# A change to a kernel

A Trainium2 kernel in raw Bass. Each change is traced through the code before it is run; then its result is given, and at the end why.

## The inputs

The reference program's inputs, by name, type and shape:

~~~text
x: float32 [2, 256, 512]
ctx_4096: float32 [2, 512, 512]
L0_attn_norm_w: float32 [512]
L0_attn_in_proj_w: float32 [18560, 512]
L0_attn_conv_w: float32 [10240, 4]
L0_attn_conv_b: float32 [10240]
L0_attn_dt_bias: float32 [128]
L0_attn_A_log: float32 [128]
L0_attn_Dp: float32 [128]
L0_attn_gnorm_w: float32 [8192]
L0_attn_out_proj_w: float32 [512, 8192]
L0_xattn_x1_scale: float32 [1]
L0_xattn_x1_zp: float32 [1]
L0_xattn_x2_scale: float32 [1]
L0_xattn_x2_zp: float32 [1]
L0_ffn_up: float32 [16, 32, 128]
L0_ffn_down: float32 [16, 128, 32]
L0_ffn_perm: int32 [512]
~~~

## The kernel

This version passes the check below. Parts that the changes do not touch are left out, as marked.

~~~python
from contextlib import ExitStack
import concourse.bass as bass
from concourse import mybir
F32 = mybir.dt.float32
F32R = mybir.dt.float32r
BF16 = mybir.dt.bfloat16
I32 = mybir.dt.int32
ALU = mybir.AluOpType
ACT = mybir.ActivationFunctionType
P = 128
BATCH, SEQ, D = 2, 256, 512
TOK = BATCH * SEQ
TT = TOK // P
DK = D // P
GROUPS, HEADS, HD = 8, 128, 64
# ... lines 16 to 18 left out
CT = GC // P
STEPS = GROUPS * CT
TAPS = 4
PAR = TAPS + 1
NIN = 2 + 2 * CT
# ... lines 24 to 28 left out
W_RING, RAW_RING = 6, 6
WO_RING, RAWO_RING = 4, 2
E_RING = 4
# ... lines 32 to 37 stand in the diff
    if isinstance(value, int) and value <= 0:
        return
    eng.wait_ge(sem, value)
def is_first(n):
    return isinstance(n, int) and n == 0
def is_last(n):
    return isinstance(n, int) and n == GROUPS - 1
# ... lines 45 to 83 left out
def lagged(n, t, lag):
    return (n, t - lag) if t >= lag else (n - 1, t - lag + CT)
def decoder_layer(nc, x, ctx_in, w_in, w_dt, w_out, conv_first, conv_par, norm_w, dt_bias, a_log, d_skip,
                  gnorm, quant, up, down, perm, perm_by_part, out):
    acs_dram = nc.dram_tensor("acs_rows", [HEADS, 3, BATCH, P], F32, kind="Internal").ap()
    with ExitStack() as ctx:
        def sb(name, shape, dt=F32):
            return ctx.enter_context(nc.sbuf_tensor(name, shape, dt))
        def psum(name, shape):
            return ctx.enter_context(nc.psum_tensor(name, shape, F32))
        def sem(name):
            return ctx.enter_context(nc.semaphore(name))
        res = sb("res", [P, TT, D])
        h_hi = sb("h_hi", [P, DK, TOK], F32R)
        h_lo = sb("h_lo", [P, DK, TOK], F32R)
        raw = sb("raw", [P, RAW_RING, DK * P])
        w_hi = sb("w_hi", [P, W_RING, DK * P], F32R)
        w_lo = sb("w_lo", [P, W_RING, DK * P], F32R)
        rawo = sb("rawo", [P, RAWO_RING, D])
        wo_hi = sb("wo_hi", [P, WO_RING, D], F32R)
        wo_lo = sb("wo_lo", [P, WO_RING, D], F32R)
        hid = sb("hid", [P, 4, TOK])
        gate = sb("gate", [P, 4, TOK])
        bc = sb("bc", [P, 2, TOK])
# ... lines 108 to 119 left out
        ones = sb("ones", [P, 1])
# ... lines 121 to 136 left out
        mv = sb("mv", [P, TT, 2])
        rstd = sb("rstd", [P, TT])
# ... lines 139 to 141 left out
        qs = sb("qs", [P, 4])
        qd = sb("qd", [P, 8])
        qa = sb("qa", [P, TT])
        qb = sb("qb", [P, TT])
        rowq = sb("rowq", [P, TT])
        ones_b = sb("ones_b", [P, P], BF16)
        perm_row = sb("perm_row", [P, D])
        iota_row = sb("iota_row", [P, D])
        perm_col_i = sb("perm_col_i", [P, DK], I32)
# ... lines 151 to 156 stand in the diff
        ps_y = psum("ps_y", [P, 512])
        ps_t = psum("ps_t", [P, 512])
        s_x = [sem(f"x_loaded{t}") for t in range(TT)]
# ... lines 160 to 164 left out
        s_ctx = [sem(f"context_loaded{i}") for i in range(2)]
        s_hi = sem("w_hi_done")
        s_lo = sem("w_lo_done")
        s_ohi = sem("wo_hi_done")
        s_olo = sem("wo_lo_done")
        s_in = sem("in_ready")
# ... lines 171 to 195 left out
        s_ou = sem("wo_used")
        s_oin = sem("out_half_ready")
        s_of = sem("out_added")
# ... lines 199 to 219 left out
        s_dtw = sem("dt_weights_split")
        s_perm = sem("perm_loaded")
        s_pk = sem("perm_kept")
# ... lines 223 to 236 stand in the diff
        s_x1 = sem("norm_scaled")
        s_q1 = sem("norm_quantised")
# ... lines 239 to 244 stand in the diff
        s_px = sem("row_terms_added")
        s_f = sem("features")
        s_ft = sem("features_turned")
        s_fhi = sem("features_hi")
        s_flo = sem("features_lo")
        s_p = sem("features_permuted")
        s_phi = sem("permuted_hi")
        s_plo = sem("permuted_lo")
        s_up = sem("up_ready")
        s_gl = sem("gelu_done")
# ... lines 255 to 257 left out
        s_store = sem("out_tile_ready")
        s_out = sem("out_stored")
        e_flat = e[:, :, :, :, :, :].rearrange("p s h k b i -> p (s h k b i)").rearrange("p (a n) -> p a n", n=TOK)
        v = gate
        u_in = e_flat[:, 0:TT, :]
        sp_e, sp_w, sp_v, sp_a = (gate[:, i, :] for i in range(4))
        sp_c, sp_l = e_flat[:, 4, :], e_flat[:, 5, :]
        dt_h, acs = z[:, 0, :], z[:, 1, :]
        one_row, sp_r, r1 = sq[:, :], sqsum[:, :], e_flat[:, 6, :]
        perm_row_i = perm_row[:, :].bitcast(I32)
        wdt_raw = rawo[:, 0, :]
# ... lines 269 to 290 stand in the diff
            if tile[0] == "B0":
                return 16
            return (NIN // RAW_RING * 16) * place(n, tile)[0] + 16 * (ring_index(n, tile) // RAW_RING + 1)
# ... lines 294 to 308 left out
        def _(sp):
            def load_in(n, tile):
                j = tile_index(n, tile)
                wait(sp, s_lo, j - RAW_RING + 1)
                sp.dma_start(raw[:, w_slot(n, tile), :], w_in[bass.ds(j, 1), :, :].rearrange("a p c -> (a p) c"))\
                  .then_inc(s_raw[w_slot(n, tile)], 16)
            for t in range(TT):
                sp.dma_start(res[:, t, :], x[t * P:(t + 1) * P, :]).then_inc(s_x[t], 16)
            sp.dma_start(wdt_raw, w_dt).then_inc(s_wdt, 16)
# ... lines 318 to 321 left out
            for dst, src in loads:
                sp.dma_start(dst, src).then_inc(s_par, 16)
            def load_out(m, q):
                wait(sp, s_olo, CT * m + q - RAWO_RING + 1)
                sp.dma_start(rawo[:, q % RAWO_RING, :], w_out[bass.ds(CT * m + q, 1), :, :]
                             .rearrange("a p c -> (a p) c")).then_inc(s_rawo[q % RAWO_RING], 16)
            def load_rows(m, q):
                u = CT * m + q
                wait(sp, s_y, u - E_RING + 1)
# ... lines 331 to 333 left out
            def load_context(c):
                wait(sp, s_q2, c - 1)
                sp.dma_start(craw[:, c % 2, :], ctx_in[c // DK, (c % DK) * P:(c % DK + 1) * P, :])\
                  .then_inc(s_ctx[c % 2], 16)
            def store_acs():
                sp.wait_ge(s_dtv, 3)
                for k in range(3):
                    sp.dma_start(acs_dram[:, k, :, :], acs.rearrange("p (b c i) -> p c b i", b=BATCH, c=2)
                                 [:, min(k, 1), :, :]).then_inc(s_acs, 16)
                sp.wait_ge(s_acs, 16 * 3)
                sp.wait_ge(s_res, TT)
            def step(n, t):
                if t + 1 < CT and not (is_first(n) and t < 3):
                    load_rows(n, t + 1)
                if t + 1 == CT and not is_last(n):
# ... lines 349 to 356 stand in the diff
                    load_out(0, 1)
                if is_first(n) and t == 2:
                    store_acs()
                    for q in range(E_RING):
                        load_rows(0, q)
# ... lines 362 to 367 stand in the diff
                step(0, t)
            with sp.Fori(1, GROUPS - 1) as n:
                for t in range(CT):
                    step(n, t)
            sp.dma_start(perm_row_i, perm.partition_broadcast(P)).then_inc(s_perm, 16)
            sp.dma_start(perm_col_i[:, :], perm_by_part).then_inc(s_perm, 16)
# ... lines 374 to 388 stand in the diff
            pool.wait_ge(s_pp, 3)
            pool.affine_select(out=ident[:, :], in_=ident[:, :], compare_op=ALU.not_equal, fill=1.0, base=0,
# ... lines 391 to 396 left out
            pool.iota(iota_row[:, :], [[1, D]], base=0, channel_multiplier=0,
                      allow_small_or_imprecise_dtypes=True).then_inc(s_iota, 1)
            pool.iota(dcol[:, :], [[P, DK]], base=0, channel_multiplier=1,
                      allow_small_or_imprecise_dtypes=True).then_inc(s_iota, 1)
# ... lines 401 to 403 left out
            pool.tensor_tensor(wo_lo[:, dt_slot, :], wdt_raw, wo_hi[:, dt_slot, :].bitcast(F32),
                               ALU.subtract).then_inc(s_dtw, 1)
            def split(j, slot):
                pool.wait_ge(s_hi, j + 1)
                wait(pool, s_in, j - W_RING + 1)
                pool.tensor_tensor(w_lo[:, slot, :], raw[:, slot, :], w_hi[:, slot, :].bitcast(F32),
                                   ALU.subtract).then_inc(s_lo, 1)
            def split_in(n, tile):
                split(tile_index(n, tile), w_slot(n, tile))
            def split_out(m, q):
                u = CT * m + q
                pool.wait_ge(s_ohi, u + 1)
                wait(pool, s_ou, u - WO_RING + 1)
                pool.tensor_tensor(wo_lo[:, q % WO_RING, :], rawo[:, q % RAWO_RING, :],
                                   wo_hi[:, q % WO_RING, :].bitcast(F32), ALU.subtract).then_inc(s_olo, 1)
# ... lines 419 to 445 left out
            def step(n, t):
                tiles = following(n, t)
                lead = is_first(n) and t < 4
# ... lines 449 to 489 left out
            last_m = GROUPS - 1
            decays_off(last_m, CT - 2)
            add_square(last_m, CT - 3)
            split_out(last_m, CT - 2)
# ... lines 494 to 509 stand in the diff
                act.wait_ge(s_raw[slot], loaded)
                wait(act, s_in, j - W_RING + 1)
                act.activation(w_hi[:, slot, :], raw[:, slot, :], ACT.Copy).then_inc(s_hi, 1)
            def cast_in(n, tile):
                cast(tile_index(n, tile), w_slot(n, tile), raw_count(n, tile))
            def cast_out(m, q):
                act.wait_ge(s_rawo[q % RAWO_RING], (CT // RAWO_RING * 16) * m + 16 * (q // RAWO_RING + 1))
                wait(act, s_ou, CT * m + q - WO_RING + 1)
                act.activation(wo_hi[:, q % WO_RING, :], rawo[:, q % RAWO_RING, :], ACT.Copy).then_inc(s_ohi, 1)
            def tap0(n, tile):
                act.wait_ge(s_in, tile_index(n, tile) + 1)
                if tile == ("h", 0):
                    act.wait_ge(s_curc, n + 1)
                if tile[0] == "h":
                    wait(act, s_z1, CT * n + tile[1] - 3)
                else:
                    act.wait_ge(s_sc, 2 * n + 2)
                at = param_slot(tile) * PAR
                act.activation(conv_dst(tile), in_bank(n, tile), ACT.Identity, scale=curc[:, at + 3:at + 4],
                               bias=curc[:, at + 4:at + 5]).then_inc(s_tap0, 1)
            def tanh_of(c, order, dst):
                act.wait_ge(s_taps, c + 1)
                wait(act, s_conv, c - 1)
                act.activation(th[:, order % 2, :], dst, ACT.Tanh, scale=0.5).then_inc(s_cth, 1)
            def conv_tanh(n, tile):
                tanh_of(conv_index(n, tile), conv_order(n, tile), conv_dst(tile))
            def tap0_first(tile):
                act.wait_ge(s_in, tile_index(0, tile) + 1)
                par, at = conv_par_of(tile)
                act.activation(conv_dst(tile), in_bank(0, tile), ACT.Identity, scale=par[:, at + 3:at + 4],
                               bias=par[:, at + 4:at + 5]).then_inc(s_tap0, 1)
            def gate_tanh(m, q):
                act.wait_ge(s_in, tile_index(m, ("g", q)) + 1)
                wait(act, s_gate, CT * m + q)
                act.activation(gth[:, :], in_bank(m, ("g", q)), ACT.Tanh, scale=0.5).then_inc(s_gth, 1)
            def exps(m, q):
                u = CT * m + q
                act.wait_ge(s_msk, u + 1)
                if q == 0:
                    act.wait_ge(s_curg, 2 * m + 2)
                for late in (0, 1):
                    for hh in range(2):
                        for b in range(BATCH):
                            h = 2 * q + hh
                            a = e[:, q % E_RING, hh, 2, b, :] if late else e[:, q % E_RING, hh, 0:2, b, :]
                            last = act.activation(a, a, ACT.Exp, bias=nag[:, 2 * b + late, h:h + 1])
                    last.then_inc(s_exp, 1)
            def z_high_and_square(m, q):
                u = CT * m + q
                act.wait_ge(s_z, u + 1)
                wait(act, s_ou, u - 3)
                act.activation(z_hi[:, q % 4, :], z[:, q % 2, :], ACT.Copy,
                               scale=curs[:, CT + q:CT + q + 1]).then_inc(s_zhi, 1)
                if q == 0:
                    wait(act, s_ss, m)
# ... lines 565 to 570 stand in the diff
            def dt_log():
                act.wait_ge(s_dtv, 2)
# ... lines 573 to 575 left out
                act.activation(sp_r, sp_l, ACT.Exp, scale=-1.0).then_inc(s_dta, 1)
            def step(n, t):
                tiles = following(n, t)
                extra, earlier = extra_of(n, t), extra_of(n, t - 1)
                lead = is_first(n) and t < 4
                if not (is_first(n) and t < 2):
                    gate_tanh(*lagged(n, t, 2))
                for tile in tiles:
                    cast_in(*tile)
                if earlier:
# ... lines 586 to 591 stand in the diff
                if not lead:
                    exps(*lagged(n, t, 1))
# ... lines 594 to 610 left out
            act.activation(wo_hi[:, dt_slot, :], wdt_raw, ACT.Copy).then_inc(s_pa, 1)
# ... lines 612 to 615 left out
            for k in range(DK):
                act.activation(h_hi[:, k, :], ps_o[:, k, :], ACT.Copy, scale=nw[:, k:k + 1]).then_inc(s_nhi, 1)
# ... lines 618 to 626 left out
                for t in range(CT):
                    step(n, t)
# ... lines 629 to 670 stand in the diff
            def step_of(ins):
                chain[0] += 1
                ins.then_inc(s_v, 1)
                dve.wait_ge(s_v, chain[0])
            dve.memset(ones[:, :], 1.0)
            dve.memset(ones_b[:, :], 1.0)
            dve.memset(one_row, 1.0)
            for t in range(TT):
                dve.wait_ge(s_x[t], 16)
                dve.bn_stats(stats[:, t, :], res[:, t, :]).then_inc(s_v, 1)
            for t in range(TT):
                dve.wait_ge(s_v, t + 1)
                dve.bn_aggr(mv[:, t, :], stats[:, t, :]).then_inc(s_v, 1)
            chain[0] = 2 * TT
            dve.wait_ge(s_v, 2 * TT)
            dve.tensor_scalar(rstds[:, 0, :], mv[:, :, 1], EPS, None, ALU.add).then_inc(s_var, 1)
# ... lines 687 to 690 left out
            for t in range(TT):
                dve.tensor_scalar(v[:, t, :], res[:, t, :], mv[:, t, 0:1], rstds[:, 1, t:t + 1],
                                  ALU.subtract, ALU.mult).then_inc(s_nt, 1)
            for t in range(TT):
                dve.tensor_scalar(u_in[:, t, :], res[:, t, :], mv[:, t, 0:1], rstds[:, 0, t:t + 1],
                                  ALU.subtract, ALU.mult).then_inc(s_u, 1)
            dve.wait_ge(s_par, 16 * 8)
            for k in range(DK):
                dve.wait_ge(s_nhi, k + 1)
                dve.scalar_tensor_tensor(h_lo[:, k, :], ps_o[:, k, :], nw[:, k:k + 1],
                                         h_hi[:, k, :].bitcast(F32), ALU.mult, ALU.subtract).then_inc(s_nlo, 1)
# ... lines 702 to 724 left out
            def dt_keep():
                dve.wait_ge(s_dtt, 1)
                dve.tensor_scalar(naT[:, :, :], ps_t[:, :].rearrange("p (c h) -> p c h", c=TT), -1.0, None,
                                  ALU.mult).then_inc(s_dtT, 1)
                dve.wait_ge(s_dtt, 2)
                dve.tensor_scalar(dtT[:, :, :], ps_y[:, :].rearrange("p (c h) -> p c h", c=TT), 0.5, None,
                                  ALU.mult).then_inc(s_dtT, 1)
# ... lines 732 to 736 left out
            def quant_params():
# ... lines 738 to 741 left out
                dve.tensor_copy(perm_col[:, :], perm_col_i[:, :]).then_inc(s_pk, 1)
                for k in range(2):
# ... lines 744 to 763 stand in the diff
                    dve.wait_ge(s_pk, 2)
                    dve.wait_ge(s_in, LEAD + NIN * GROUPS - 1)
                dve.tensor_scalar(take[:, k, :], perm_row[:, :], dcol[:, k:k + 1], None, ALU.is_equal)\
                   .then_inc(s_tp, 1)
                dve.tensor_scalar(put[:, k, :], iota_row[:, :], perm_col[:, k:k + 1], None, ALU.is_equal)\
                   .then_inc(s_tp, 1)
            def taps_of(c, dst, bank, par, at):
# ... lines 771 to 780 left out
            def silu_of(c, order, dst):
                dve.wait_ge(s_cth, c + 1)
                dve.scalar_tensor_tensor(dst, th[:, order % 2, :], 1.0, dst, ALU.add, ALU.mult).then_inc(s_conv, 1)
# ... lines 784 to 791 left out
            def turned(m, q):
                u = CT * m + q
                dve.wait_ge(s_t, u + 1)
                wait(dve, s_y, u - 1)
# ... lines 796 to 810 left out
            def decays_diagonal(m, q):
                u = CT * m + q
                dve.wait_ge(s_exp, 2 * u + 2)
                if q == 0:
                    dve.wait_ge(s_gm, 2 * m + 2)
                a = e[:, q % E_RING, :, 0::2, :, :].rearrange("p h k b i -> p h k (b i)")
                g = gm[:, 0::2, :, :].rearrange("p k b i -> p k (b i)").unsqueeze(1)\
                    .broadcast_to([P, 2, 2, BATCH * P])
                dve.tensor_tensor(a, a, g, ALU.mult).then_inc(s_ma, 1)
# ... lines 820 to 858 left out
            def step(n, t):
                extra, earlier = extra_of(n, t), extra_of(n, t - 1)
                lead = is_first(n) and t < 4
# ... lines 862 to 907 left out
                if not lead:
                    z_low(*lagged(n, t, 2))
                if t == 1 and not is_first(n) or t == 2 and is_first(n):
# ... lines 911 to 918 stand in the diff
            skip_params()
            for t in range(CT):
# ... lines 921 to 923 left out
                    step(n, t)
            quant_params()
# ... lines 926 to 940 stand in the diff
                for t in tiles:
                    dve.bn_aggr(mv[:, t, :], stats[:, t, :]).then_inc(s_v, 1)
                chain[0] += 2
                dve.wait_ge(s_v, chain[0])
                two = slice(tiles[0], tiles[0] + 2)
                dve.tensor_scalar(rstd[:, two], mv[:, two, 1], EPS, None, ALU.add).then_inc(s_ev, 1)
            def statistics(t):
                dve.bn_stats(stats[:, t, :], res[:, t, :]).then_inc(s_v, 1)
                chain[0] += 1
            def quant_scales(tiles):
                two = slice(tiles[0], tiles[0] + 2)
                step_of(dve.tensor_scalar(qa[:, two], rstd[:, two], qd[:, 0:1], None, ALU.mult))
                step_of(dve.tensor_tensor(qb[:, two], mv[:, two, 0], qa[:, two], ALU.mult))
# ... lines 954 to 962 stand in the diff
                for t in pair:
                    add_output(t)
                dve.wait_ge(s_of, TT * last_m + pair[1] + 1)
                for t in pair:
                    statistics(t)
                if 2 in pair:
                    dve.wait_ge(s_ep, 1)
                    quant_scales((0, 1))
                variance(pair)
            round_norm(0)
            round_norm(1)
            dve.wait_ge(s_ep, 2)
# ... lines 975 to 1013 stand in the diff
                src = feature_bank(k)
                step_of(dve.tensor_copy(f_hi[:, k, :], src))
# ... lines 1016 to 1022 stand in the diff
                (lh, ll), (rh, rl) = lhs, rhs
                pe.matmul(dst, lh, rh, start=first, stop=False)
                pe.matmul(dst, lh, rl, start=False, stop=False)
                return pe.matmul(dst, ll, rh, start=False, stop=last)
# ... lines 1027 to 1041 left out
            pe.matmul(ps_t[:, 0:GROUPS * CT], sel[:, :], d2[:, :], start=True, stop=True).then_inc(s_skip, 1)
            def project_tile(j, slot, bank):
                pe.wait_ge(s_lo, j + 1)
# ... lines 1045 to 1048 left out
                last.then_inc(s_in, 1)
# ... lines 1050 to 1065 left out
            def project(n, tile):
                bank_taken_from(n, tile)
                project_tile(tile_index(n, tile), w_slot(n, tile), in_bank(n, tile))
# ... lines 1069 to 1086 left out
            def scores(n):
# ... lines 1088 to 1092 left out
                for b in range(BATCH):
                    at = b * SEQ
# ... lines 1095 to 1098 left out
                for b in range(BATCH):
                    at = b * SEQ + P
# ... lines 1101 to 1103 left out
            def outputs(m, q):
                u = CT * m + q
                pe.wait_ge(s_tf, u + 1)
                pe.wait_ge(s_ma, u + 1)
                pe.wait_ge(s_mb, u + 1)
                wait(pe, s_z1, u)
                if q == 0:
                    pe.wait_ge(s_gm, 2 * m + 2)
                for b in range(BATCH):
                    at = b * SEQ
                    for half_seq in range(2):
                        for hh in range(2):
                            rows_ = slice(HD * hh, HD * (hh + 1))
                            w = hdt[:, q % 2, 2 * b + half_seq, HD * hh:HD * (hh + 1)]
                            if half_seq == 0:
                                last = pe.matmul(ps_y[rows_, at:at + SEQ], w, e[:, q % E_RING, hh, 0:2, b, :],
                                                 start=True, stop=False, skip_group_check=True)
                            else:
                                last = pe.matmul(ps_y[rows_, at + P:at + SEQ], w, e[:, q % E_RING, hh, 2, b, :],
                                                 start=False, stop=True, skip_group_check=True)
                last.then_inc(s_y, 1)
# ... lines 1125 to 1131 left out
            def last_token_sums():
                pe.wait_ge(s_tf, STEPS)
                pe.wait_ge(s_sqs, (CT - 1) * GROUPS - 1)
                pe.wait_ge(s_sq, STEPS)
                for t in range(TT):
                    for part in (sqsum, sq):
                        last = pe.matmul(ps_t[:, t:t + 1], part[:, t * P:(t + 1) * P], ones[:, :],
                                         start=(part is sqsum), stop=(part is sq))
                last.then_inc(s_ss, 1)
            def out_tile(m, q):
                u = CT * m + q
                pe.wait_ge(s_zlo, u + 1)
                pe.wait_ge(s_olo, u + 1)
                if is_first(m) and q == 0:
                    pe.wait_ge(s_taps, conv_index(0, ("h", 2)) + 1)
                    pe.wait_ge(s_gate, 1)
                for t in range(TT):
                    cols = slice(t * P, (t + 1) * P)
                    if q == 0:
                        wait(pe, s_of, TT * m - TT + t + 1)
                    last = split3(out_bank(t), (z_hi[:, q % 4, cols], z_lo[:, q % 4, cols]),
                                  (wo_hi[:, q % WO_RING, :], wo_lo[:, q % WO_RING, :]), q == 0, q == CT - 1)
                    if is_last(m) and q == CT - 1 and t == 1:
                        last.then_inc(s_oin, 1)
                last.then_inc(s_ou, 1)
            def step(n, t):
                tiles = step_tiles(n, t)
                lead = is_first(n) and t < 4
# ... lines 1160 to 1162 left out
                if is_first(n) and t == 3:
                    turn(0, 0)
                    turn(0, 1)
                    outputs(0, 0)
                if not lead:
                    turn(*lagged(n, t, 1))
# ... lines 1169 to 1181 stand in the diff
                    turn(0, 2)
                    outputs(0, 1)
                    out_tile(0, 0)
            project_tile(0, 0, ps_in[:, 0, :])
# ... lines 1186 to 1190 left out
            for t in range(CT):
                step(GROUPS - 1, t)
            last_m = GROUPS - 1
# ... lines 1194 to 1283 stand in the diff
_INS = ["x", "ctx", "w_in", "w_dt", "w_out", "conv_first", "conv_par", "norm_w", "dt_bias", "a_log", "d_skip",
        "gnorm", "quant", "up", "down", "perm", "perm_by_part"]
def lay_out(np, i):
    w = np.asarray(i["L0_attn_in_proj_w"])
    bcn = GROUPS * P
    def tiles(rows):
        r = rows.reshape(-1, P, DK, P)
# ... lines 1291 to 1313 left out
    return {
        "x": np.asarray(i["x"]).reshape(TOK, D),
        "ctx": np.asarray(i["ctx_4096"]),
        "w_in": w_in, "w_dt": w_dt, "w_out": w_out, "conv_first": conv_first, "conv_par": conv_par,
        "norm_w": np.asarray(i["L0_attn_norm_w"]).reshape(DK, P).T,
        "dt_bias": np.asarray(i["L0_attn_dt_bias"]).reshape(HEADS, 1),
        "a_log": np.asarray(i["L0_attn_A_log"]).reshape(HEADS, 1),
# ... lines 1321 to 1328 stand in the diff
def kernel(**inputs):
    import numpy as np
# ... lines 1331 to 1333 left out
    laid = lay_out(np, inputs)
# ... lines 1335 to 1343 left out
~~~

## The check

Each version is built for the chip and then run in the instruction-level simulator with its race detector on. The run must end, and the outputs must be finite and agree with the reference within bounds. A version can fail by a data race, a semaphore race, a deadlock, NaN or inf, wrong values, a read of memory that it has not written, or a refusal by the build. The simulator fills memory that was never written with NaN and refuses most reads of bytes that still belong to an earlier tile.

## Change 1, to the kernel above

~~~diff
--- before.py
+++ after.py
@@ -32,6 +32,7 @@
 MASKED = -1e30
 CTX = 512
 FH, FD, FM = 16, 32, 128
+WARM_A, WARM_B = 18, 20
 MAGIC = 1.5 * 2.0 ** 23
 B_STEP, C_STEP = 4, 6
 def wait(eng, sem, value):
@@ -151,6 +152,8 @@
         perm_col = sb("perm_col", [P, DK])
         dcol = sb("dcol", [P, DK])
         craw = sb("craw", [P, 2, D])
+        offset = sb("offset", [P, 1])
+        negrow = sb("negrow", [1, P])
         q2 = sb("q2", [P, BATCH * DK, D], BF16)
         ps_in = psum("ps_in", [P, 2, 512])
         ps_o = psum("ps_o", [P, TT, 512])
@@ -223,14 +226,14 @@
         s_iota = sem("numbers_ready")
         s_qd = sem("quant_params")
         s_cs = sem("context_scaled")
-        s_cc = sem("context_clipped")
+        s_cc = sem("context_rounded")
         s_q2 = sem("context_quantised")
         s_ffw = sem("ffn_loaded")
         s_tp = sem("take_put_ready")
-        s_upz = sem("up_zeroed")
         s_uph = sem("up_hi_done")
         s_upl = sem("up_lo_done")
         s_cq = sem("q2_sums_ready")
+        s_cr = sem("q2_sums_kept")
         s_ev = sem("variance_ready")
         s_ep = sem("rstd_ready")
         s_aff = sem("quant_scales")
@@ -239,6 +242,7 @@
         s_q1t = sem("q1_turned")
         s_q1a = sem("q1T_kept_scalar")
         s_q1v = sem("q1T_kept_vector")
+        s_late = sem("residual_finished")
         s_rs = sem("q1_sums_ready")
         s_rq = sem("row_terms_ready")
         s_pr = sem("product_ready")
@@ -269,22 +273,24 @@
         dt_slot = WO_RING - 1
         e1 = e_flat[:, 0:TT, :]
         q1 = e_flat[:, 4:6, :].rearrange("p a n -> p (a n)").bitcast(BF16).rearrange("p (t d) -> p t d", t=TT)
-        q1T = e_flat[:, 6:8, :].rearrange("p a n -> p (a n)").bitcast(BF16).rearrange("p (k n) -> p k n", k=DK)
+        q1T = e_flat[:, 6:8, :].rearrange("p a n -> p (a n)").bitcast(BF16)\
+            .rearrange("p (b k n) -> p b k n", b=BATCH, k=DK)
         take = w_hi[:, 0:DK, :]
         put = w_lo[:, 0:DK, :]
-        up_raw = rawo[:, 0, :].rearrange("p (a m) -> p a m", a=DK)
-        up_hi, up_lo = (a[:, :, :].rearrange("p k (j m) -> p k j m", j=4) for a in (wo_hi, wo_lo))
-        down_sb = rawo[:, 1, :].rearrange("p (h d) -> p h d", h=FH)
+        up_raw = raw[:, 0, :].rearrange("p (k m) -> p k m", k=DK)
+        down_sb = raw[:, 1, :].rearrange("p (h d) -> p h d", h=FH)
+        up_hi, up_lo = (w[:, DK, :].rearrange("p (k m) -> p k m", k=DK) for w in (w_hi, w_lo))
+        colrow = craw[0:1, :, :]
         f_hi, f_lo = h_hi, h_lo
         p_hi, p_lo = z_hi, z_lo
-        gel = [gate[:, i, :] for i in range(4)] + [hid[:, i, :] for i in range(4)] + \
-            [e_flat[:, i, :] for i in range(4, 10)] + [bc[:, i, :] for i in range(2)]
+        gel = [gate[:, i:i + 2, :] for i in (0, 2)] + [hid[:, i:i + 2, :] for i in (0, 2)] + \
+            [e_flat[:, i:i + 2, :] for i in (4, 6, 8)] + [bc[:, :, :]]
         def out_bank(t):
             return ps_o[:, t, :]
         def feature_bank(k):
             return (ps_in[:, 0, :], ps_in[:, 1, :], ps_y[:, :], ps_t[:, :])[k]
-        def wide_bank(i):
-            return ps_o[:, i % 4, :]
+        def up_banks(i):
+            return ps_o[:, 2 * (i % 2):2 * (i % 2) + 2, :]
         def w_slot(n, tile):
             return ring_index(n, tile) % W_RING
         def raw_count(n, tile):
@@ -349,8 +355,6 @@
                     load_rows(n + 1, 0)
                 for tile in after_following(n, t):
                     load_in(*tile)
-                if is_last(n):
-                    load_context(t)
                 if is_first(n) and t == 1:
                     sp.wait_ge(s_dtw, 1)
                     load_out(0, 0)
@@ -362,6 +366,8 @@
                 if is_first(n) and t < 3:
                     return
                 load_out(*lagged(n, t, 1))
+                if is_last(n):
+                    load_context(t)
             for tile in step_tiles(0, 0) + step_tiles(0, 1):
                 load_in(*tile)
             for t in range(CT):
@@ -374,15 +380,16 @@
             for t in range(CT):
                 step(GROUPS - 1, t)
             load_out(GROUPS - 1, CT - 1)
-            sp.wait_ge(s_olo, STEPS)
-            sp.dma_start(up_raw, up).then_inc(s_ffw, 16)
-            sp.dma_start(down_sb, down).then_inc(s_ffw, 16)
+            sp.wait_ge(s_lo, NIN * GROUPS)
+            sp.dma_start(raw[:, 0, :], up).then_inc(s_ffw, 16)
+            sp.dma_start(raw[:, 1, :], down).then_inc(s_ffw, 16)
             for t in range(TT):
                 sp.wait_ge(s_store, t + 1)
                 sp.dma_start(out[t * P:(t + 1) * P, :], res[:, t, :]).then_inc(s_out, 16)
             sp.wait_ge(s_out, 16 * TT)
         @block.gpsimd
         def _(pool):
+            pool.memset(offset[:, :], -(MAGIC + 128.0))
             pool.memset(half[:, :, :], -0.5).then_inc(s_pp, 1)
             pool.memset(ident[:, :], 0.0).then_inc(s_pp, 1)
             pool.memset(sel[:, :], 1.0).then_inc(s_pp, 1)
@@ -494,16 +501,12 @@
             decays_off(last_m, CT - 1)
             split_out(last_m, CT - 1)
             add_square(last_m, CT - 2)
+            pool.wait_ge(s_uph, 1)
+            pool.tensor_tensor(up_lo, up_raw, up_hi.bitcast(F32), ALU.subtract).then_inc(s_upl, 1)
             group_rms(last_m)
             for k, tiles in enumerate((slice(0, 2), slice(2, 4), slice(0, 2), slice(2, 4))):
                 pool.wait_ge(s_ev, k + 1)
                 pool.tensor_tensor(rstd[:, tiles], rstd[:, tiles], half[:, 0, tiles], ALU.pow).then_inc(s_ep, 1)
-            pool.wait_ge(s_ep, 4)
-            for j in range(4):
-                r = slice(FD * j, FD * (j + 1))
-                pool.wait_ge(s_uph, j + 1)
-                pool.tensor_tensor(up_lo[r, :, j, :], up_raw[r, :, :], up_hi[r, :, j, :].bitcast(F32),
-                                   ALU.subtract).then_inc(s_upl, 1)
         @block.scalar
         def _(act):
             def cast(j, slot, loaded):
@@ -565,6 +568,14 @@
                 else:
                     wait(act, s_sqs, (CT - 1) * m + q - 1)
                 act.activation(sqsum[:, :] if q == 0 else sq[:, :], z[:, q % 2, :], ACT.Square).then_inc(s_sq, 1)
+            def context_scale(c):
+                act.wait_ge(s_ctx[c % 2], 16 * (c // 2 + 1))
+                act.wait_ge(s_qd, 1)
+                act.activation(craw[:, c % 2, :], craw[:, c % 2, :], ACT.Relu, scale=qd[:, 1:2], bias=qs[:, 3:4])\
+                   .then_inc(s_cs, 1)
+            def context_keep(c):
+                act.wait_ge(s_cc, c + 1)
+                act.activation(q2[:, c, :], craw[:, c % 2, :], ACT.Identity, bias=offset[:, :]).then_inc(s_q2, 1)
             def dt_exp():
                 act.wait_ge(s_dtv, 1)
                 act.activation(sp_e, sp_a, ACT.Exp, scale=-1.0).then_inc(s_dta, 1)
@@ -586,6 +597,10 @@
                     conv_tanh(n, earlier)
                 if not lead:
                     cast_out(*lagged(n, t, 2))
+                if is_last(n) and t >= 2:
+                    context_keep(t - 2)
+                if is_last(n) and t >= 1:
+                    context_scale(t - 1)
                 tap0(n, ("h", t))
                 if is_first(n) and t == 3:
                     exps(0, 1)
@@ -629,42 +644,46 @@
             for t in range(CT):
                 step(GROUPS - 1, t)
             last_m = GROUPS - 1
+            exps(last_m, CT - 1)
             gate_tanh(last_m, CT - 2)
-            exps(last_m, CT - 1)
+            context_scale(CT - 1)
+            context_keep(CT - 2)
             cast_out(last_m, CT - 2)
             z_high_and_square(last_m, CT - 2)
             cast_out(last_m, CT - 1)
+            context_keep(CT - 1)
             gate_tanh(last_m, CT - 1)
+            act.wait_ge(s_ffw, 32)
+            act.wait_ge(s_in, NIN * GROUPS)
+            act.activation(up_hi, up_raw, ACT.Copy).then_inc(s_uph, 1)
             z_high_and_square(last_m, CT - 1)
             act.preload_act_table(ACT.Gelu)
-            for t in range(TT):
+            def norm_scale(t):
                 act.wait_ge(s_aff, t // 2 + 1)
-                act.activation(e1[:, t, :], res[:, t, :], ACT.Identity, scale=qa[:, t:t + 1],
+                act.activation(e1[:, t, :], res[:, t, :], ACT.Relu, scale=qa[:, t:t + 1],
                                bias=qb[:, t:t + 1]).then_inc(s_x1, 1)
+            act.wait_ge(s_cq, 1)
+            act.activation(colrow, ps_in[0:1, :, :], ACT.Copy).then_inc(s_cr, 1)
+            for t in range(TT):
+                norm_scale(t)
             act.wait_ge(s_q1t, 1)
-            act.activation(q1T[:, 0:2, :].rearrange("p a n -> p (a n)"), ps_y[:, :].bitcast(BF16), ACT.Copy)\
+            act.activation(q1T[:, 0, :, :], ps_y[:, :].bitcast(BF16).rearrange("p (k n) -> p k n", k=DK), ACT.Copy)\
                .then_inc(s_q1a, 1)
-            act.wait_ge(s_rq, 1)
-            for t in range(TT):
-                act.activation(res[:, t, :], res[:, t, :], ACT.Identity, bias=rowq[:, t:t + 1]).then_inc(s_px, 1)
-            act.wait_ge(s_ffw, 32)
-            act.wait_ge(s_ou, STEPS)
-            for w in (wo_hi, wo_lo):
-                act.activation(w[:, :, :].rearrange("p a n -> p (a n)"), ones[:, :].broadcast_to([P, WO_RING * D]),
-                               ACT.Copy, scale=0.0).then_inc(s_upz, 1)
-            act.wait_ge(s_upz, 2)
-            for j in range(4):
-                r = slice(FD * j, FD * (j + 1))
-                act.activation(up_hi[r, :, j, :], up_raw[r, :, :], ACT.Copy).then_inc(s_uph, 1)
+            act.wait_ge(s_q1t, 2)
+            act.activation(q1T[:, 1, 0:2, :], ps_t[:, :].bitcast(BF16).rearrange("p (k n) -> p k n", k=DK)[:, 0:2, :],
+                           ACT.Copy).then_inc(s_q1a, 1)
             act.wait_ge(s_ft, 1)
             for k in range(DK):
                 act.activation(f_hi[:, k, :], feature_bank(k), ACT.Copy).then_inc(s_fhi, 1)
+            act.wait_ge(s_rq, 1)
+            for t in range(TT):
+                act.activation(res[:, t, :], res[:, t, :], ACT.Identity, bias=rowq[:, t:t + 1]).then_inc(s_late, 1)
             for k in range(DK):
                 act.wait_ge(s_p, k + 1)
-                act.activation(p_hi[:, k, :], wide_bank(k), ACT.Copy).then_inc(s_phi, 1)
-            for h in range(FH):
-                act.wait_ge(s_up, h + 1)
-                act.activation(gel[h], wide_bank(h), ACT.Gelu).then_inc(s_gl, 1)
+                act.activation(p_hi[:, k, :], feature_bank(k), ACT.Copy).then_inc(s_phi, 1)
+            for i in range(FH // 2):
+                act.wait_ge(s_up, i + 1)
+                act.activation(gel[i], up_banks(i), ACT.Gelu).then_inc(s_gl, 1)
         @block.vector
         def _(dve):
             chain = [0]
@@ -744,20 +763,16 @@
                     dve.reciprocal(qd[:, k:k + 1], qs[:, 2 * k:2 * k + 1])
                     dve.tensor_scalar(qd[:, 2 + k:3 + k], qs[:, 2 * k + 1:2 * k + 2], -128.0, None, ALU.add)
                 step_of(dve.tensor_tensor(qd[:, 4:5], qs[:, 0:1], qs[:, 2:3], ALU.mult))
-                dve.scalar_tensor_tensor(qd[:, 5:6], qd[:, 2:3], -1.0, qd[:, 4:5], ALU.mult, ALU.mult)
+                step_of(dve.tensor_scalar(qd[:, 5:6], qd[:, 2:3], -1.0, None, ALU.mult))
+                dve.wait_ge(s_iota, 1)
+                dve.tensor_scalar(negrow[:, :], iota_row[0:1, 0:P], 0.0, qd[0:1, 5:6], ALU.mult, ALU.add)
                 dve.tensor_scalar(qd[:, 6:7], qd[:, 2:3], float(D), None, ALU.mult)
                 dve.scalar_tensor_tensor(qd[:, 7:8], qd[:, 3:4], -1.0, qd[:, 4:5], ALU.mult, ALU.mult)\
                    .then_inc(s_qd, 1)
-            def context(c):
-                dve.wait_ge(s_ctx[c % 2], 16 * (c // 2 + 1))
-                if c == 0:
-                    dve.wait_ge(s_qd, 1)
-                a = craw[:, c % 2, :]
-                dve.tensor_scalar(a, a, qd[:, 1:2], qs[:, 3:4], ALU.mult, ALU.add).then_inc(s_cs, 1)
+            def context_round(c):
                 dve.wait_ge(s_cs, c + 1)
-                dve.tensor_scalar(a, a, 0.0, 255.0, ALU.max, ALU.min).then_inc(s_cc, 1)
-                dve.wait_ge(s_cc, c + 1)
-                dve.tensor_scalar(q2[:, c, :], a, MAGIC, -(MAGIC + 128.0), ALU.add, ALU.add).then_inc(s_q2, 1)
+                dve.tensor_scalar(craw[:, c % 2, :], craw[:, c % 2, :], 255.0, MAGIC, ALU.min, ALU.add)\
+                   .then_inc(s_cc, 1)
             def one_hot(k):
                 if k == 0:
                     dve.wait_ge(s_iota, 2)
@@ -911,8 +926,8 @@
                     masked_scores(n)
                 if t == 2 and not is_first(n):
                     mean_square(n - 1)
-                if is_last(n):
-                    context(t)
+                if is_last(n) and t >= 1:
+                    context_round(t - 1)
             dt_abs()
             taps(0, ("B0", 0))
             dt_w()
@@ -926,15 +941,19 @@
             for t in range(CT):
                 step(GROUPS - 1, t)
             last_m = GROUPS - 1
+            decays_diagonal(last_m, CT - 2)
             gated(last_m, CT - 2)
-            decays_diagonal(last_m, CT - 2)
             turned(last_m, CT - 1)
             skip_and_gate(last_m, CT - 2)
             decays_diagonal(last_m, CT - 1)
             z_low(last_m, CT - 2)
+            context_round(CT - 1)
             gated(last_m, CT - 1)
+            one_hot(0)
             skip_and_gate(last_m, CT - 1)
             z_low(last_m, CT - 1)
+            for k in range(1, DK):
+                one_hot(k)
             mean_square(last_m)
             def variance(tiles):
                 dve.wait_ge(s_v, chain[0])
@@ -954,9 +973,12 @@
                 dve.tensor_scalar(qb[:, two], qb[:, two], -1.0, qs[:, 1:2], ALU.mult, ALU.add).then_inc(s_aff, 1)
             def round_norm(t):
                 dve.wait_ge(s_x1, t + 1)
-                step_of(dve.tensor_scalar(e1[:, t, :], e1[:, t, :], 0.0, 255.0, ALU.max, ALU.min))
-                dve.tensor_scalar(q1[:, t, :], e1[:, t, :], MAGIC, -(MAGIC + 128.0), ALU.add, ALU.add)\
-                   .then_inc(s_q1, 1)
+                step_of(dve.tensor_scalar(e1[:, t, :], e1[:, t, :], 255.0, MAGIC, ALU.min, ALU.add))
+                dve.tensor_scalar(q1[:, t, :], e1[:, t, :], -(MAGIC + 128.0), None, ALU.add).then_inc(s_q1, 1)
+            def normalise(t):
+                dve.wait_ge(s_ep, 3 + t // 2)
+                dve.tensor_scalar(e1[:, t, :], res[:, t, :], mv[:, t, 0:1], rstd[:, t:t + 1],
+                                  ALU.subtract, ALU.mult).then_inc(s_f, 1)
             dve.wait_ge(s_r, GROUPS)
             for pair, ready in (((0, 1), (s_oin, 1)), ((2, 3), (s_ou, STEPS))):
                 dve.wait_ge(*ready)
@@ -975,39 +997,34 @@
             quant_scales((2, 3))
             round_norm(2)
             round_norm(3)
-            for k in range(DK):
-                one_hot(k)
-            dve.wait_ge(s_cq, 1)
-            for t in range(2):
-                step_of(dve.scalar_tensor_tensor(res[:, t, :], ps_in[:, t // 2, :], qd[:, 5:6], res[:, t, :],
-                                                 ALU.mult, ALU.add))
-            dve.wait_ge(s_q1t, 1)
-            dve.tensor_copy(q1T[:, 2:4, :].rearrange("p a n -> p (a n)"), ps_t[:, :].bitcast(BF16)).then_inc(s_q1v, 1)
-            for t in range(2, TT):
-                step_of(dve.scalar_tensor_tensor(res[:, t, :], ps_in[:, t // 2, :], qd[:, 5:6], res[:, t, :],
-                                                 ALU.mult, ALU.add))
-            dve.wait_ge(s_rs, 1)
-            dve.tensor_scalar(rowq[:, :], ps_y[:, 0:TT], qd[:, 6:7], qd[:, 7:8], ALU.subtract, ALU.mult)\
-               .then_inc(s_rq, 1)
-            for t in range(TT):
-                dve.wait_ge(s_px, t + 1)
+            dve.wait_ge(s_q1t, 2)
+            dve.tensor_copy(q1T[:, 1, 2:4, :], ps_t[:, :].bitcast(BF16).rearrange("p (k n) -> p k n", k=DK)[:, 2:4, :])\
+               .then_inc(s_q1v, 1)
+            def add_product(t):
                 dve.wait_ge(s_pr, t + 1)
                 step_of(dve.scalar_tensor_tensor(res[:, t, :], out_bank(t), qd[:, 4:5], res[:, t, :],
                                                  ALU.mult, ALU.add))
                 statistics(t)
-                if t % 2:
-                    variance((t - 1, t))
-            for t in range(TT):
-                dve.wait_ge(s_ep, 3 + t // 2)
-                dve.tensor_scalar(e1[:, t, :], res[:, t, :], mv[:, t, 0:1], rstd[:, t:t + 1],
-                                  ALU.subtract, ALU.mult).then_inc(s_f, 1)
+            add_product(0)
+            add_product(1)
+            variance((0, 1))
+            add_product(2)
+            normalise(0)
+            normalise(1)
+            add_product(3)
+            variance((2, 3))
+            dve.wait_ge(s_rs, 1)
+            dve.tensor_scalar(rowq[:, :], ps_y[:, 0:TT], qd[:, 6:7], qd[:, 7:8], ALU.subtract, ALU.mult)\
+               .then_inc(s_rq, 1)
+            normalise(2)
+            normalise(3)
             for k in range(DK):
                 dve.wait_ge(s_fhi, k + 1)
                 dve.tensor_tensor(f_lo[:, k, :], feature_bank(k), f_hi[:, k, :].bitcast(F32), ALU.subtract)\
                    .then_inc(s_flo, 1)
             for k in range(DK):
                 dve.wait_ge(s_phi, k + 1)
-                dve.tensor_tensor(p_lo[:, k, :], wide_bank(k), p_hi[:, k, :].bitcast(F32), ALU.subtract)\
+                dve.tensor_tensor(p_lo[:, k, :], feature_bank(k), p_hi[:, k, :].bitcast(F32), ALU.subtract)\
                    .then_inc(s_plo, 1)
             for k in range(DK):
                 dve.wait_ge(s_dn, k + 1)
@@ -1016,7 +1033,8 @@
                 dve.tensor_tensor(f_lo[:, k, :], src, f_hi[:, k, :].bitcast(F32), ALU.subtract).then_inc(s_dlo, 1)
             for t in range(TT):
                 dve.wait_ge(s_fin, t + 1)
-                dve.tensor_tensor(res[:, t, :], res[:, t, :], wide_bank(t), ALU.add).then_inc(s_store, 1)
+                dve.wait_ge(s_late, t + 1)
+                dve.tensor_tensor(res[:, t, :], res[:, t, :], out_bank(t), ALU.add).then_inc(s_store, 1)
         @block.tensor
         def _(pe):
             def split3(dst, lhs, rhs, first, last):
@@ -1169,13 +1187,13 @@
                     outputs(*lagged(n, t, 2))
                 for tile in tiles[1:-1]:
                     project(*tile)
-                if not lead:
-                    out_tile(*lagged(n, t, 3))
+                project(*tiles[-1])
                 if t == 1 and not is_first(n):
                     scores(n)
                 if t == 2 and not is_first(n):
                     token_sums(n - 1)
-                project(*tiles[-1])
+                if not lead:
+                    out_tile(*lagged(n, t, 3))
                 if is_first(n) and t == 2:
                     scores(0)
                 if is_first(n) and t == 3:
@@ -1194,90 +1212,102 @@
             turn(last_m, CT - 1)
             outputs(last_m, CT - 2)
             project(last_m, ("g", CT - 1))
+            outputs(last_m, CT - 1)
             out_tile(last_m, CT - 3)
-            outputs(last_m, CT - 1)
             out_tile(last_m, CT - 2)
+            last_token_sums()
+            out_tile(last_m, CT - 1)
+            def keep_busy(bank, count):
+                for _ in range(count):
+                    pe.matmul(bank, ones_b[:, :], q2[:, 0, :], start=True, stop=True, skip_group_check=True)
             pe.wait_ge(s_q2, BATCH * DK)
             pe.wait_ge(s_taps, LEAD_CONV + NCONV * GROUPS - 2)
             pe.wait_ge(s_gate, STEPS)
             for b in range(BATCH):
                 for k in range(DK):
-                    last = pe.matmul(ps_in[:, b, :], ones_b[:, :], q2[:, b * DK + k, :],
+                    last = pe.matmul(ps_in[0:1, b, :], ones_b[:, 0:1], q2[:, b * DK + k, :],
                                      start=(k == 0), stop=(k == DK - 1))
             last.then_inc(s_cq, 1)
-            last_token_sums()
-            out_tile(last_m, CT - 1)
             pe.wait_ge(s_z1, STEPS)
+            keep_busy(ps_y[:, :], WARM_A)
+            pe.wait_ge(s_cr, 1)
+            pe.wait_ge(s_of, TT * GROUPS)
+            for t in range(TT):
+                pe.matmul(out_bank(t), negrow[:, :], colrow[:, t // 2, :], start=True, stop=False,
+                          skip_group_check=True)
             pe.wait_ge(s_ms, GROUPS)
             for t in range(TT):
                 pe.wait_ge(s_q1, t + 1)
                 for k in range(DK):
-                    bank = (ps_t if k >= 2 else ps_y)[:, :].bitcast(BF16)
-                    at = (k % 2) * TOK + t * P
+                    bank = (ps_y, ps_t)[t // 2][:, :].bitcast(BF16)
+                    at = k * 2 * P + (t % 2) * P
                     last = pe.transpose(bank[:, at:at + P], q1[:, t, k * P:(k + 1) * P], ident_b[:, :])
-            last.then_inc(s_q1t, 1)
-            def product(t, ks):
-                for k in ks:
-                    last = pe.matmul(out_bank(t), q1T[:, k, t * P:(t + 1) * P], q2[:, (t // 2) * DK + k, :],
-                                     start=(k == 0), stop=(k == DK - 1), skip_group_check=True)
-                return last
-            pe.wait_ge(s_q1a, 1)
-            pe.wait_ge(s_of, TT * GROUPS)
-            for t in range(TT):
-                product(t, (0, 1))
-            pe.wait_ge(s_q1v, 1)
-            for t in range(TT):
+                if t % 2:
+                    last.then_inc(s_q1t, 1)
+            for t in range(TT):
+                pe.wait_ge(s_q1a, t // 2 + 1)
+                if t // 2:
+                    pe.wait_ge(s_q1v, 1)
                 for k in range(DK):
-                    last = pe.matmul(ps_y[:, t:t + 1], q1T[:, k, t * P:(t + 1) * P], ones_b[:, 0:1],
-                                     start=(k == 0), stop=(k == DK - 1))
+                    last = pe.matmul(out_bank(t), q1T[:, t // 2, k, (t % 2) * P:(t % 2 + 1) * P],
+                                     q2[:, (t // 2) * DK + k, :], start=False, stop=(k == DK - 1),
+                                     skip_group_check=True)
+                last.then_inc(s_pr, 1)
+            for t in range(TT):
+                for k in range(DK):
+                    last = pe.matmul(ps_y[:, t:t + 1], q1T[:, t // 2, k, (t % 2) * P:(t % 2 + 1) * P],
+                                     ones_b[:, 0:1], start=(k == 0), stop=(k == DK - 1))
             last.then_inc(s_rs, 1)
-            for t in range(TT):
-                product(t, (2, 3)).then_inc(s_pr, 1)
+            keep_busy(ps_in[:, 0, :], WARM_B)
             for t in range(TT):
                 pe.wait_ge(s_f, t + 1)
+                if t == 0:
+                    pe.wait_ge(s_rq, 1)
                 for k in range(DK):
                     last = pe.transpose(feature_bank(k)[:, t * P:(t + 1) * P], e1[:, t, k * P:(k + 1) * P],
                                         ident[:, :])
             last.then_inc(s_ft, 1)
             pe.wait_ge(s_tp, 2 * DK)
-            for d in range(DK):
-                pe.wait_ge(s_flo, d + 1)
-                for k in range(DK):
+            for k in range(DK):
+                for d in range(DK):
+                    pe.wait_ge(s_flo, max(k, d) + 1)
                     for part in (f_hi, f_lo):
-                        last = pe.matmul(wide_bank(k), take[:, d, k * P:(k + 1) * P], part[:, d, :],
+                        last = pe.matmul(feature_bank(k), take[:, d, k * P:(k + 1) * P], part[:, d, :],
                                          start=(d == 0 and part is f_hi), stop=(d == DK - 1 and part is f_lo),
                                          skip_group_check=True)
-                    if d == DK - 1:
-                        last.then_inc(s_p, 1)
-            def up_product(h):
-                if h < 4:
-                    pe.wait_ge(s_plo, h + 1)
-                else:
-                    pe.wait_ge(s_gl, h - 3)
-                if h >= 4 and h % 4 == 0:
-                    pe.wait_ge(s_plo, h // 4 + 1)
-                k, j = h // 4, h % 4
-                split3(wide_bank(h), (up_hi[:, k, j, :], up_lo[:, k, j, :]), (p_hi[:, k, :], p_lo[:, k, :]),
-                       True, True).then_inc(s_up, 1)
+                last.then_inc(s_p, 1)
+            def up_pair(i):
+                k, heads = i // 2, (2 * (i % 2), 2 * (i % 2) + 1)
+                pe.wait_ge(s_plo, k + 1)
+                wait(pe, s_gl, i - 1)
+                for w, p in ((up_hi, p_hi), (up_hi, p_lo), (up_lo, p_hi)):
+                    for j in heads:
+                        r = slice(FD * j, FD * (j + 1))
+                        last = pe.matmul(ps_o[:, j, :], w[r, k, :], p[r, k, :], start=(w is up_hi and p is p_hi),
+                                         stop=(w is up_lo), skip_group_check=True)
+                last.then_inc(s_up, 1)
             def down_product(k):
-                pe.wait_ge(s_gl, 4 * k + 4)
+                pe.wait_ge(s_gl, 2 * k + 2)
                 for h in range(4 * k, 4 * k + 4):
                     last = pe.matmul(feature_bank(k)[FD * (h % 4):FD * (h % 4) + FD, :], down_sb[:, h, :],
-                                     gel[h], start=True, stop=True, skip_group_check=True)
+                                     gel[h // 2][:, h % 2, :], start=True, stop=True, skip_group_check=True)
                 last.then_inc(s_dn, 1)
             def put_back(k, t):
                 pe.wait_ge(s_dlo, k + 1)
                 for part in (f_hi, f_lo):
-                    last = pe.matmul(wide_bank(t), part[:, k, t * P:(t + 1) * P], put[:, k, :],
+                    last = pe.matmul(out_bank(t), part[:, k, t * P:(t + 1) * P], put[:, k, :],
                                      start=(k == 0 and part is f_hi), stop=(k == DK - 1 and part is f_lo),
                                      skip_group_check=True)
                 if k == DK - 1:
                     last.then_inc(s_fin, 1)
-            pe.wait_ge(s_upl, 4)
-            for h in range(FH):
-                up_product(h)
-            for k in range(DK):
-                down_product(k)
+            pe.wait_ge(s_upl, 1)
+            up_pair(0)
+            up_pair(1)
+            for k in range(1, DK):
+                up_pair(2 * k)
+                up_pair(2 * k + 1)
+                down_product(k - 1)
+            down_product(DK - 1)
             for k in range(DK):
                 for t in range(TT):
                     put_back(k, t)
@@ -1321,8 +1351,8 @@
         "d_skip": np.asarray(i["L0_attn_Dp"]).reshape(GROUPS * CT, 2).T,
         "gnorm": np.asarray(i["L0_attn_gnorm_w"]).reshape(GROUPS * CT, P).T,
         "quant": quant,
-        "up": np.asarray(i["L0_ffn_up"]).reshape(DK, P, FM).transpose(1, 0, 2),
-        "down": np.asarray(i["L0_ffn_down"]).transpose(1, 0, 2),
+        "up": np.asarray(i["L0_ffn_up"]).reshape(DK, P, FM).transpose(1, 0, 2).reshape(P, DK * FM),
+        "down": np.asarray(i["L0_ffn_down"]).transpose(1, 0, 2).reshape(P, FH * FD),
         "perm": np.asarray(i["L0_ffn_perm"]),
         "perm_by_part": np.asarray(i["L0_ffn_perm"]).reshape(DK, P).T,
     }
~~~

### Trace

1. The diff, hunk by hunk:
 - WARM_A=18 and WARM_B=20; new `offset` [P,1] and `negrow` [1,P]; `s_upz` goes, `s_cr` and `s_late` come.
 - q1T becomes (b k n); up/down weights move to `raw` slots 0 and 1, up_hi/lo to slot DK=4 of w_hi/w_lo; `colrow` is a craw row; gel entries become pairs; `up_banks` pairs ps_o banks.
 - sp: load_context follows load_out; ffn loads wait on s_lo.
 - pool: offset memset; one up_lo subtract.
 - act: context scale/keep, up_hi, colrow, both q1T copies, late residual, paired Gelu.
 - dve: negrow, context_round, earlier one_hot, new product/normalise order.
 - pe: project before out_tile, last sums earlier, keep_busy, K=1 product, permute into feature banks, up_pair.
 - host: `up`, `down` flattened.

2. Context pipeline. CT=8 (d_skip is 128 heads as 64 pairs), and there are 8 contexts. Does the craw ring close? load_context(c) waits `s_q2, c - 1`: for c=2, s_q2≥1 means keep(0) has read slot 0. Last, c=7 waits s_q2≥6, that is keep(5), which act issues in step t=7. scale(0..6) run in steps 1..7, scale(7) in the tail; rounds and keeps follow by s_cs and s_cc. The dve tail reaches round(7) after z_low(6), whose z_high(6) act issues before keep(7). No cycle.

3. Values. Relu then `255.0, MAGIC, ALU.min, ALU.add`, then Identity with bias -(MAGIC+128): MAGIC+128 is exact in fp32, so clip, round and shift are as before. `offset` is written by the first pool instruction, and act uses it many pool increments later. negrow reads iota_row behind `s_iota, 1` and qd[5] behind step_of; the later s_qd increment on the same FIFO engine covers it.

4. FFN weights. Is raw free when sp writes it? `s_lo, NIN * GROUPS` is 18*8=144; one_hot's `LEAD + NIN * GROUPS - 1` gives the same 144 for LEAD=1 (144 = 8 groups of B, C, 8 h, 8 g), so it is attainable. All casts and splits of raw are then done. up_hi takes w_hi slot 4 after `s_in, NIN * GROUPS`; pool's up_lo waits s_uph. take/put use slots 0 to 3 only. Act waits for s_ffw before z_high(7); sp's chain to it needs s_lo and load_out(7), which needs s_olo 62, and cast_out(5) is in act step 7. This ends.

5. outputs(7) needs turned(7), decays(7) and s_z1 63; dve issues skip_and_gate(6) and decays_diagonal(7) before needing outputs(7). last_token_sums needs s_sqs 55 and s_sq 64; z_high(7) needs s_ou≥60, met by out_tile(3) in step 6 (60). mean_square follows one_hot, which waits for nothing later. Within steps, project(tiles[-1]) now precedes out_tile and scores; bank_taken_from and much of dve step are left out, so nothing can be shown against that.

6. Product. s_cq fills ps_in rows 0; act copies colrow after it, when s_q2=8 has already freed craw. PE waits s_cr and s_of, then opens each ps_o bank with start=True at K=1 and adds four bf16 matmuls with start=False: same bank, all 128 output partitions, so the accumulation is continuous. -zp*colsum inside, times qd[4] afterwards, equals the old qd[5] term.

7. Transposes and copies of q1T. Banks: `bank = (ps_y, ps_t)[t // 2]`, at = k*256 + (t%2)*128. t=0,1 fill ps_y, s_q1t becomes 1; t=2,3 fill ps_t, s_q1t becomes 2. Act copies all of ps_y after s_q1t≥1. Then act has `act.wait_ge(s_q1t, 2)` and reads ps_t for k 0:2 (bf16 columns 0 to 511, bytes 0 to 1023). Dve has `dve.wait_ge(s_q1t, 2)` and reads ps_t for k 2:4 (bytes 1024 to 2047). The destinations differ, but both read the one 2 KiB bank ps_t on all four quadrants.

8. Does any line order those two reads? Act's copy increments s_q1a; dve does not wait on s_q1a before its copy. Dve's increments s_q1v; act does not wait on s_q1v. Before, dve's last earlier op is round_norm(3), which leads to s_q1 4, to the transposes, and to s_q1t 2; after that both are released by the same increment. If act has finished the ps_y copy, they start together. The Trainium skill's PSUM page says two engines on one bank × quadrant collide even read against read and at disjoint columns, and that the hardware does not arbitrate. The removed code gave ps_y to act and ps_t to dve, so this sharing is new.

9. Correction sought: is the act copy possibly always late? The ps_y copy of 1024 bf16 columns on act may still run when s_q1t reaches 2, so act might start after dve; dve's copy is then half that size, and overlap depends on timing. Nothing in the code excludes it.

10. Remaining places. rowq reads ps_y columns 0 to 3; PE waits s_rq before feature transposes into ps_y. Act's late residual writes res after s_ft, which needs s_f 4, so all normalise reads are over; the row constant drops out of the normalisation. Permute into feature_bank(k) waits `s_flo, max(k, d) + 1`: at k=0,d=0 flo 1 frees bank 0. up_pair(i) waits s_gl≥i-1, so up_pair(2) needs Gelu 0, banks 0 and 1. Row strips j go to separate banks. down_product(k-1) comes after up_pair(2k), which waited s_plo k+1. gel has 2+2+3+1=8 pairs for FH=16. put_back follows s_gl 8. keep_busy writes ps_y after s_z1 64 and ps_in after s_cr. Each closes on the named wait.

11. Weighing: values, rings and waits hold. One access pair is unordered: act and dve both read ps_t after s_q1t 2, where the two engines' PSUM accesses examined above are otherwise ordered or in separate banks. The bytes are disjoint and both are reads, so a detector that looks only at writes would stay silent; one that checks PSUM banks would report it. The forecast is a PSUM bank conflict, with considerable doubt.

Verdict before the run: it fails with a data race (chance of passing: 47 in 100).

### Result

The version failed with a data race.

~~~text
PsumBankConflict: PSUM bank conflict (core 0): Activation READ(ps_t) and the earlier DVE READ(ps_t) both use PSUM bank 7, partitions 0-31, and nothing orders them: the earlier instruction is DVE instruction #885 and engine Activation is only synchronized with DVE instructions through #884.
Prior Instruction I-3337 : DVE TensorCopy wait:S[q1_turned]>=2 out=[dt.bfloat16@e_set+7680:[[12288, 128], [1, 512]]] in=[dt.bfloat16@ps_t_set+512:[[1024, 128], [1, 512]]]  update:S[q1T_kept_vector]++1
Current Instruction I-2286 : ACT Activation wait:S[q1_turned]>=2 out=[dt.bfloat16@e_set+7168:[[12288, 128], [1, 512]]] in=[dt.bfloat16@ps_t_set:[[1024, 128], [1, 512]], 0, 1, 0] func=ActivationFunctionType.Copy  update:S[q1T_kept_scalar]++1
~~~

## Trying a fix

Steps 7 and 8 found it: Activation I-2286 and DVE I-3337 both read `ps_t`, bank 7, on `S[q1_turned]>=2` alone. The repair can order the reads; a DVE wait for `s_q1a` 2 keeps the split copy.

~~~diff
--- before.py
+++ after.py
@@ -999,4 +999,5 @@
             round_norm(3)
             dve.wait_ge(s_q1t, 2)
+            dve.wait_ge(s_q1a, 2)
             dve.tensor_copy(q1T[:, 1, 2:4, :], ps_t[:, :].bitcast(BF16).rearrange("p (k n) -> p k n", k=DK)[:, 2:4, :])\
                .then_inc(s_q1v, 1)
~~~

The second `s_q1a` increment comes when Activation has finished its `ps_t` read, so the DVE read follows it. Activation needs only `s_q1t` 2 for that copy, hence no cycle, and exactly two increments exist. Later PE writes to `ps_t` still follow both copies through `s_q1a` 2 and `s_q1v` 1. The main risk is a fault in the later permutation, up or down products that this stop hid. Chance of passing: 83 in 100.

The patched version passed the check.

The pass confirms that the bank conflict is gone and that no second fault shows under the checker; the patched version was not run on a chip. The added wait cures the fault: DVE starts its read once ACT has finished with `ps_t`. It gives up the overlap of the two half-bank copies, but the split between the engines and all other parts of the change stay.

## Why change 1 failed

The rule that decides the case comes from the Trainium skill's PSUM page: two engines on one bank and 32-partition quadrant must be ordered, reads against reads included. In the passing kernel one wait also released both copies, but ACT read `ps_y` and DVE read `ps_t`. The same page measured such colliding reads on trn2 as an error and mostly wrong data, so on a chip the copied data is at risk whenever the two copies overlap.

The trace in hindsight. Steps 7 and 8 decided it, and they hold. Step 11 left open whether a detector would ignore two reads of disjoint bytes; the message settles that this one checks banks. Step 9's timing doubt did not matter, since the report rests on missing order. Step 4 supposed LEAD=1, whose line is left out, and step 5 left `bank_taken_from` and much of the DVE step open; the patched version's pass shows no fault there under the checker. The trace named no second fault.

To carry over. When a PSUM bank's evacuation is split between ScalarE and VectorE, check that the two reads are ordered or lie in different banks or quadrants; disjoint columns and a shared wait on the producer do not separate them.
